# A change to a kernel

A Trainium2 kernel in raw Bass. Each change is traced through the code before it is run; then its result is given, and at the end why.

## The inputs

From the reference program:

~~~python
kernel_name = 'mk_seq_preln_d1_jaxref_r8_c82277'
_drawn_inputs = setup_inputs
def setup_inputs(seed: int=0):
    np.random.seed(seed)
    _w = jnp.asarray
    def _L0_attn_setup():
        import jax, jax.numpy as jnp
        import numpy as np
        D_ATT_IN = 128
        NUM_HEADS = 16
        D_Q = 64
        D_V = 64
        D_MODEL = 128
        def _trunc_normal(key, shape, std):
            return jax.random.truncated_normal(key, -3.0, 3.0, shape, dtype=jnp.float32) * std
        key = jax.random.key(seed)
        k_x, k_q, k_k, k_v, k_o = jax.random.split(key, 5)
        def init_w(k, out_f, in_f):
            s = np.sqrt(2.0 / (in_f + out_f))
            return _trunc_normal(k, (out_f, in_f), s)
        return {'in_features': jax.random.normal(k_x, (4, 256, D_ATT_IN), dtype=jnp.float32), 'w_q': init_w(k_q, NUM_HEADS * D_Q, D_ATT_IN), 'w_k': init_w(k_k, NUM_HEADS * D_Q, D_ATT_IN), 'w_v': init_w(k_v, NUM_HEADS * D_V, D_ATT_IN), 'w_o': init_w(k_o, D_MODEL, NUM_HEADS * D_V)}
    _L0_attn_in = _L0_attn_setup()
    def _L0_ffn_setup():
        import jax, jax.numpy as jnp
        import numpy as np
        E, K, D, H = (8, 2, 128, 256)
        B, S = (1, 128)
        def _grouped_swiglu(x_sorted, counts, w1, w2, w3):
            if hasattr(jax.lax, 'ragged_dot'):
                gs = counts.astype(jnp.int32)
                h = jax.nn.silu(jax.lax.ragged_dot(x_sorted, w1, gs)) * jax.lax.ragged_dot(x_sorted, w3, gs)
                return jax.lax.ragged_dot(h, w2, gs)
            pos = jnp.arange(x_sorted.shape[0])
            eid = jnp.searchsorted(jnp.cumsum(counts), pos, side='right')
            out = jnp.zeros((x_sorted.shape[0], w2.shape[-1]), x_sorted.dtype)
            for e in range(w1.shape[0]):
                xm = jnp.where((eid == e)[:, None], x_sorted, 0.0)
                he = jax.nn.silu(xm @ w1[e]) * (xm @ w3[e])
                out = out + he @ w2[e]
            return out
        key = jax.random.key(seed)
        k0, k1, k2, k3, k4 = jax.random.split(key, 5)
        sD = 1.0 / np.sqrt(D)
        sH = 1.0 / np.sqrt(H)
        return {'hidden_states': jax.random.normal(k0, (B, S, D), jnp.float32), 'gate_w': jax.random.normal(k1, (E, D), jnp.float32) * sD, 'w1': jax.random.normal(k2, (E, D, H), jnp.float32) * sD, 'w2': jax.random.normal(k3, (E, H, D), jnp.float32) * sH, 'w3': jax.random.normal(k4, (E, D, H), jnp.float32) * sD}
    _L0_ffn_in = _L0_ffn_setup()
    _d = {'L0_attn_in_features': _L0_attn_in['in_features'], 'L0_attn_w_q': _L0_attn_in['w_q'], 'L0_attn_w_k': _L0_attn_in['w_k'], 'L0_attn_w_v': _L0_attn_in['w_v'], 'L0_attn_w_o': _L0_attn_in['w_o'], 'L0_ffn_gate_w': _L0_ffn_in['gate_w'], 'L0_ffn_w1': _L0_ffn_in['w1'], 'L0_ffn_w2': _L0_ffn_in['w2'], 'L0_ffn_w3': _L0_ffn_in['w3']}
    _x0 = _d['L0_attn_in_features']
    _d['L0_attn_in_features'] = jax.random.normal(jax.random.fold_in(jax.random.key(seed), 1), (4, 1024, 128), dtype=_x0.dtype)
    del _x0
    return _d
def setup_inputs(seed=0):
    import zlib
    import numpy as np
    out = dict(_drawn_inputs(seed))
    spreads = {}
    factors = {}
    for name, (base, spread) in spreads.items():
        noise = np.random.default_rng([zlib.crc32(name.encode()), seed]).standard_normal(out[name].shape)
        drawn = base * np.exp(spread * noise) if base else spread * noise
        out[name] = jnp.asarray(drawn.astype(out[name].dtype))
    for name, factor in factors.items():
        out[name] = (out[name] * factor).astype(out[name].dtype)
    return out
~~~

## The kernel

This version passes the check below. Parts that the changes do not touch are left out, as marked.

~~~python
from contextlib import ExitStack
import numpy as np
import concourse.bass as bass
from concourse import mybir
P = 128
B, S, D = 4, 1024, 128
E, H, K = 8, 256, 2
F_ATT = 1024
EPS = 1e-5
N_TOK = B * S
QT = S // P
PAIR = 2
NU = PAIR * QT
N_TILES = B * QT
FC = F_ATT // P
GROUPS = [(a, 4) for a in range(0, N_TILES - 8, 4)] + [(N_TILES - 8, 8)]
MOST = max(n for _, n in GROUPS)
NG = len(GROUPS)
HEAD = 4
ROWS_RING = 16
GROUPS_OF = {a + n: gr for gr, (a, n) in enumerate(GROUPS) for n in range(GROUPS[gr][1])}
ROW = D + 4
COL_DEST, COL_W = D, D + 1
STRETCH = N_TOK + P
LANES = 8
MOST_TILES = (K * N_TOK + E * (P - 1)) // P
NT = -(-MOST_TILES // LANES) * LANES
SPARE = NT - K * N_TOK // P
HALF = 4
ROWS_HALF = K * P * sum(n for _, n in GROUPS[:HALF + 1])
NT0 = (ROWS_HALF - E * (P - 1)) // P // LANES * LANES
LISTS = [(0, NT0), (NT0, NT)]
N_PARTS = 5
M0 = NT0 // LANES
XS_ROWS = E * STRETCH + SPARE * P
YB_ROWS = K * N_TOK + (E + SPARE) * P
MASK = -3.0e38
IN_RANGE = "counts add up to K * N_TOK, and the expert number of a list entry is clamped to E - 1"
WIDE = 2 * H + H // P * D
LIST0 = 4
XT_LEAD, TV_LEAD, S_LEAD = 3, 2, 1
STAT1_LEAD, NORM1_LEAD, STAT1_GROUP = 9, 4, 4
PV_LAG, X1_LAG, NORM2_LAG, X2T_LAG, L_LAG, TOP_LAG = 1, 2, 3, 4, 5, 6
ROUTE_LAG, RANK_LAG, PLACE_LAG = 6, 7, 8
def build(nc, x, w_q, w_k, w_v, w_o, gate_w, w1, w2, w3, out):
    f32, bf16 = mybir.dt.float32, mybir.dt.bfloat16
    i32, u32 = mybir.dt.int32, mybir.dt.uint32
    ALU, ACT, AX = mybir.AluOpType, mybir.ActivationFunctionType, mybir.AxisListType
    ds = bass.ds
    xs = nc.dram_tensor("expert_rows", (XS_ROWS, ROW), f32, kind="Internal").ap()
    yb = nc.dram_tensor("choice_rows", (YB_ROWS, D), f32, kind="Internal").ap()
    ctx = ExitStack()
    with ctx:
        def sb(name, shape, dt=f32):
            return ctx.enter_context(nc.sbuf_tensor(name, shape, dt))
        def pb(name):
            return ctx.enter_context(nc.psum_tensor(name, [P, 512], f32))
        def sem(name):
            return ctx.enter_context(nc.semaphore(name))
        X = sb("X", [P, N_TILES, D])
        WB = sb("WB", [P, E * WIDE])
        WE = WB[:, :].rearrange("p (e h) -> p e h", e=E)
        wq_sb, wk_sb, wo_sb, wv_sb = (WB[:, n * F_ATT:(n + 1) * F_ATT] for n in range(4))
        wq_sb, wk_sb, wv_sb = (w.rearrange("p (c d) -> p c d", c=FC) for w in (wq_sb, wk_sb, wv_sb))
        woT = sb("woT", [P, FC, P])
        A_sb, M_sb = sb("A_sb", [P, P]), sb("M_sb", [P, P])
        gw_sb, gwT = sb("gw_sb", [E, D]), sb("gwT", [P, E])
        identf, identb = sb("identf", [P, P]), sb("identb", [P, P], bf16)
        maskb = sb("maskb", [P, P], bf16)
        before = sb("before", [P, P], bf16)
        onesb = sb("onesb", [P, P], bf16)
        halves = sb("halves", [P, STAT1_GROUP])
        iota8 = sb("iota8", [P, E])
        stretch0 = sb("stretch0", [P, E])
        dests = sb("dests", [P, B // PAIR, PAIR, QT, K])
        xn = sb("xn", [P, 4, D])
        XX = sb("XX", [P, N_TILES + 4, P])
        TL = sb("TL", [P, N_TILES + L_LAG + TV_LEAD, 2 * P + E])
        Pr = sb("Pr", [P, 2, S])
        PT = sb("PT", [P, 2, S])
        negmax, rowsum, rinv = (sb(n, [P, N_TILES]) for n in ("negmax", "rowsum", "rinv"))
        bn1, bn2 = sb("bn1", [P, N_TILES, 6]), sb("bn2", [P, N_TILES, 6])
        mv1, mv2 = sb("mv1", [P, N_TILES, 2]), sb("mv2", [P, N_TILES, 2])
        ve1, ve2 = sb("ve1", [P, N_TILES]), sb("ve2", [P, N_TILES])
        rstd1, rstd2 = sb("rstd1", [P, N_TILES]), sb("rstd2", [P, N_TILES])
        rows = sb("rows", [P, ROWS_RING, K, ROW])
        top, topi = sb("top", [P, N_TILES, 8]), sb("topi", [P, N_TILES, 8], u32)
        dlog, elog = sb("dlog", [P, N_TILES, 8]), sb("elog", [P, N_TILES, 8])
        esum, einv = sb("esum", [P, N_TILES]), sb("einv", [P, N_TILES])
        hot = sb("hot", [P, N_TILES, K, E], bf16)
# ... lines 91 to 98 left out
        taken = sb("taken", [1, 2, E + 1])
        new, jump, step = (sb(n, [1, 2, E]) for n in ("new", "jump", "step"))
        pad0 = sb("pad0", [1, E], i32)
        iotat = sb("iotat", [1, NT])
        past, pasts = sb("past", [1, NT, E]), sb("pasts", [1, NT, E])
        e_of, s_of, i_of, r_of = (sb(n, [1, NT]) for n in ("e_of", "s_of", "i_of", "r_of"))
        row0, wcol = sb("row0", [1, NT], i32), sb("wcol", [1, LIST0 + NT], i32)
        padrows = sb("padrows", [P, E + SPARE, ROW])
        xt = sb("xt", [P, LANES, ROW])
        xTs = sb("xTs", [P, 2, P])
        sil, g = sb("sil", [P, 2, H]), sb("g", [P, 2, H])
        gTs = sb("gTs", [P, 2, H])
        ysb, ydest = sb("ysb", [P, LANES, D]), sb("ydest", [P, LANES], u32)
        FIN = 4
        NF = N_TILES // FIN
        ZF = 4
        yf = XX[:, 0:ZF * K * FIN, :].rearrange("p (z k i) d -> p z k i d", z=ZF, k=K)
        pS = [ctx.enter_context(nc.psum_tensor(f"scores{i}", [P, 1024], f32)) for i in range(2)]
        pT, (pM, pO) = [pb("turned0"), pb("turned1")], [pb("mixed"), pb("weighed")]
        bank = [pS[0][:, 0:512], pS[0][:, 512:], pS[1][:, 0:512], pS[1][:, 512:], *pT, pM, pO]
        x_head, x_mid, x_tail = sem("x_head"), sem("x_mid"), sem("x_tail")
        wqk_in, wv_in, wo_in, gw_in, w_in = sem("wqk_in"), sem("wv_in"), sem("wo_in"), sem("gw_in"), sem("w_in")
        const0, ident_rdy, consts, pads_rdy = sem("const0"), sem("ident_rdy"), sem("consts"), sem("pads_rdy")
        A_mm, woT_mm, M_mm, gwT_mm = sem("A_mm"), sem("woT_mm"), sem("M_mm"), sem("gwT_mm")
        A_rdy, woT_rdy, M_rdy, gwT_rdy = sem("A_rdy"), sem("woT_rdy"), sem("M_rdy"), sem("gwT_rdy")
        bn1_rdy, mv1_rdy, ve1_rdy, rstd1_rdy = sem("bn1_rdy"), sem("mv1_rdy"), sem("ve1_rdy"), sem("rstd1_rdy")
        bn2_rdy, mv2_rdy, ve2_rdy, rstd2_rdy = sem("bn2_rdy"), sem("mv2_rdy"), sem("ve2_rdy"), sem("rstd2_rdy")
        xn_rdy, xx_mm, xx_ev, tl_mm, tl_ev = sem("xn_rdy"), sem("xx_mm"), sem("xx_ev"), sem("tl_mm"), sem("tl_ev")
        s_mm, max_rdy, p_rdy = sem("s_mm"), sem("max_rdy"), sem("p_rdy")
        pt_mm, pt_ev, pv_mm, rinv_rdy, x1_rdy = sem("pt_mm"), sem("pt_ev"), sem("pv_mm"), sem("rinv_rdy"), sem("x1_rdy")
        x2_rdy, top_rdy, topi_rdy = sem("x2_rdy"), sem("top_rdy"), sem("topi_rdy")
        dlog_rdy, elog_rdy, hot_rdy, chosen_rdy = sem("dlog_rdy"), sem("elog_rdy"), sem("hot_rdy"), sem("chosen_rdy")
        newc_rdy, seen_rdy, rank_mm, place_rdy, picked_rdy = sem("newc_rdy"), sem("seen_rdy"), sem("rank_mm"), sem("place_rdy"), sem("picked_rdy")
        esum_rdy, einv_rdy, row_rdy = sem("esum_rdy"), sem("einv_rdy"), sem("row_rdy")
        scattered = [sem(f"scattered{gr}") for gr in range(NG)]
        held = sem("held")
        listing, list_rdy, pad0_rdy, padded = sem("listing"), sem("list_rdy"), sem("pad0_rdy"), sem("padded")
        xt_in = [sem(f"xt_in{j}") for j in range(LANES)]
        y_out = [sem(f"y_out{j}") for j in range(LANES)]
        xT_mm, xT_rdy, h_mm, sil_rdy, g_rdy = sem("xT_mm"), sem("xT_rdy"), sem("h_mm"), sem("sil_rdy"), sem("g_rdy")
        gT_mm, gT_rdy, y_mm, y_rdy = sem("gT_mm"), sem("gT_rdy"), sem("y_mm"), sem("y_rdy")
        yf_in = [sem(f"yf_in{j}") for j in range(ZF)]
        sum0, sum1, out_done = sem("sum0"), sem("sum1"), sem("out_done")
        N_CONST, N_PADS, M_TILES = 6 + K, 10, NT // LANES
        def is_tile(u):
            return 0 <= u < N_TILES
        def blocks(u):
            return u % NU // PAIR + 1
        def keys_of(u):
            return u // NU * NU + u % PAIR, u
        def chunks(u):
            return sum(-(-blocks(v) // 4) for v in range(u))
        def token_tile(u):
            return u // NU * NU + (u % PAIR) * QT + u % NU // PAIR
        def group_at(s, lag):
            return next((gr for gr, (a, n) in enumerate(GROUPS) if a + n - 1 + lag == s), None)
        def wait(eng, semaphore, count):
            if count > 0:
                eng.wait_ge(semaphore, count)
        def has_xx(s):
            return is_tile(s + XT_LEAD) or is_tile(s - X2T_LAG)
        def has_tl(s):
            return is_tile(s + TV_LEAD) or is_tile(s - L_LAG)
        def n_xx(s):
            return sum(has_xx(z) for z in range(-XT_LEAD, s + 1))
        def n_tl(s):
            return sum(has_tl(z) for z in range(-TV_LEAD, s + 1))
        LAST_SLOT = N_TILES - 1 + PLACE_LAG
        assert LAST_SLOT + 1 - N_TILES == LANES
        FIRST_STORE = N_TILES + 3
        def product_bank(m, j):
            return pO if isinstance(m, int) and m == 0 else bank[6 + j % 2]
        block = ctx.enter_context(nc.Block())
        @block.sync
        def _(sp):
            xv = x.rearrange("b (i p) d -> p b i d", p=P)
            Xv = X[:, :, :].rearrange("p (b i) d -> p b i d", b=B)
            for b in range(PAIR):
                sp.dma_start(Xv[:, b, 0:HEAD, :], xv[:, b, 0:HEAD, :]).then_inc(x_head, 16)
            sp.dma_start(wq_sb, w_q.rearrange("(p c) i -> p c i", p=P)).then_inc(wqk_in, 16)
            sp.dma_start(wk_sb, w_k.rearrange("(p c) i -> p c i", p=P)).then_inc(wqk_in, 16)
            sp.dma_start(wo_sb, w_o).then_inc(wo_in, 16)
            sp.dma_start(wv_sb, w_v.rearrange("(p c) i -> p c i", p=P)).then_inc(wv_in, 16)
            sp.dma_start(gw_sb[:, :], gate_w).then_inc(gw_in, 16)
            for b in range(PAIR):
                sp.dma_start(Xv[:, b, HEAD:QT, :], xv[:, b, HEAD:QT, :]).then_inc(x_mid, 16)
            for b in range(PAIR, B):
                sp.dma_start(Xv[:, b, :, :], xv[:, b, :, :]).then_inc(x_tail, 16)
            sp.wait_ge(A_mm, 1)
            sp.wait_ge(M_mm, 1)
            sp.dma_start(WE[:, :, 0:H], w1.rearrange("e p h -> p e h")).then_inc(w_in, 16)
            sp.dma_start(WE[:, :, H:2 * H], w3.rearrange("e p h -> p e h")).then_inc(w_in, 16)
            for c in range(H // P):
                sp.dma_start(WE[:, :, 2 * H + c * D:2 * H + (c + 1) * D],
                             w2.rearrange("e (t p) d -> p t e d", p=P)[:, c]).then_inc(w_in, 16)
            sp.wait_ge(pads_rdy, N_PADS)
            sp.dma_start(xs[E * STRETCH:XS_ROWS, :].rearrange("(j p) c -> p j c", p=P),
                         padrows[:, E:, :]).then_inc(padded, 16)
            def load(m):
                _, firsts = nc.values_load_multi_w_load_instructions(
                    row0[0:1, ds(m * LANES, LANES)], engines=[sp.engine], min_val=0, max_val=XS_ROWS - P,
                    skip_runtime_bounds_check_because=IN_RANGE)
                for j, r in enumerate(firsts):
                    if not isinstance(m, int) or m >= 1:
                        sp.wait_ge(y_rdy, m * LANES + j - LANES + 1)
                    sp.dma_start(xt[:, j, :], xs[ds(r, P), :]).then_inc(xt_in[j], 16)
            def rows_of(groups):
                for gr in groups:
                    sp.wait_ge(scattered[gr], 16 * K * GROUPS[gr][1])
# ... lines 208 to 216 left out
            for e, r in enumerate(starts):
                sp.dma_start(xs[ds(r, P), :], padrows[:, e, :]).then_inc(padded, 16)
            load(M0 - 1)
            rows_of(range(HALF + 1, NG))
# ... lines 221 to 228 left out
            def fetch(c):
                for k in range(K):
                    sp.dma_start(yf[:, c % ZF, k, :, :], yv[:, k, c, :, :]).then_inc(yf_in[c % ZF], 16)
# ... lines 232 to 240 left out
        def _(pool):
            nc.gpsimd.memset(identf[:, :], 0.0).then_inc(const0, 1)
            pool.wait_ge(const0, 1)
            nc.gpsimd.affine_select(out=identf[:, :], in_=identf[:, :], compare_op=ALU.not_equal, fill=1.0,
                                    base=0, pattern=[[-1, P]], channel_multiplier=1).then_inc(ident_rdy, 1)
            nc.gpsimd.memset(halves[:, :], -0.5).then_inc(consts, 1)
            def rstd_1(u0):
                t = slice(u0, u0 + STAT1_GROUP)
                pool.wait_ge(mv1_rdy, u0 + STAT1_GROUP)
                nc.gpsimd.tensor_scalar_add(ve1[:, t], mv1[:, t, 1], EPS).then_inc(ve1_rdy, 1)
                pool.wait_ge(ve1_rdy, u0 // STAT1_GROUP + 1)
                nc.gpsimd.tensor_tensor(rstd1[:, t], ve1[:, t], halves[:, :], ALU.pow).then_inc(rstd1_rdy, 1)
            def rstd_2(u):
                pool.wait_ge(mv2_rdy, u + 1)
                nc.gpsimd.tensor_scalar_add(ve2[:, u:u + 1], mv2[:, u, 1:2], EPS).then_inc(ve2_rdy, 1)
                pool.wait_ge(ve2_rdy, u + 1)
                nc.gpsimd.tensor_tensor(rstd2[:, u:u + 1], ve2[:, u:u + 1], halves[:, 0:1],
                                        ALU.pow).then_inc(rstd2_rdy, 1)
            def more_constants():
                nc.gpsimd.memset(maskb[:, :], 0.0).then_inc(const0, 1)
                nc.gpsimd.memset(onesb[:, :], 1.0).then_inc(consts, 1)
                pool.wait_ge(const0, 2)
                pool.wait_ge(consts, 2)
                nc.gpsimd.affine_select(out=maskb[:, :], in_=maskb[:, :], compare_op=ALU.is_ge, fill=MASK,
                                        base=0, pattern=[[-1, P]], channel_multiplier=1).then_inc(consts, 1)
                nc.gpsimd.tensor_copy(identb[:, :], identf[:, :]).then_inc(consts, 1)
                nc.gpsimd.affine_select(out=before[:, :], in_=onesb[:, :], compare_op=ALU.is_gt, fill=0.0,
                                        base=0, pattern=[[1, P]], channel_multiplier=-1).then_inc(consts, 1)
                nc.gpsimd.memset(seen[:, 0, :], 0.0).then_inc(consts, 1)
                for k in range(K):
                    nc.gpsimd.iota(dests[:, :, :, :, k].bitcast(u32), [[NU * P, B // PAIR], [S, PAIR], [P, QT]],
                                   base=k * N_TOK, channel_multiplier=1).then_inc(consts, 1)
                nc.gpsimd.iota(iota8[:, :], [[1, E]], base=0, channel_multiplier=0,
                               allow_small_or_imprecise_dtypes=True).then_inc(pads_rdy, 1)
                nc.gpsimd.iota(stretch0[:, :], [[STRETCH, E]], base=0, channel_multiplier=0,
                               allow_small_or_imprecise_dtypes=True).then_inc(pads_rdy, 1)
                nc.gpsimd.iota(iotat[:, :], [[1, NT]], base=0, channel_multiplier=0,
                               allow_small_or_imprecise_dtypes=True).then_inc(pads_rdy, 1)
                nc.gpsimd.memset(zero8[:, :], 0.0).then_inc(pads_rdy, 1)
                nc.gpsimd.memset(cum[:, :, :], 0.0).then_inc(pads_rdy, 1)
                nc.gpsimd.memset(taken[:, :, :], 0.0).then_inc(pads_rdy, 1)
                nc.gpsimd.memset(wcol[:, 0:LIST0].bitcast(f32), 0.0).then_inc(pads_rdy, 1)
                nc.gpsimd.memset(rows[:, :, :, D:ROW], 0.0).then_inc(pads_rdy, 1)
                nc.gpsimd.memset(padrows[:, :, :], 0.0).then_inc(pads_rdy, 1)
                pool.wait_ge(pads_rdy, N_PADS - 1)
                nc.gpsimd.iota(padrows[:, :, COL_DEST].bitcast(u32), [[P, E + SPARE]], base=K * N_TOK,
                               channel_multiplier=1).then_inc(pads_rdy, 1)
            def scatter(gr, u, k):
                if (u, k) == (GROUPS[gr][0], 0):
                    pool.wait_ge(row_rdy, gr + 1)
                nc.gpsimd.indirect_dma_start(
                    xs, bass.IndirectOffsetOnAxis(ap=slots[:, u, k:k + 1], axis=0),
                    rows[:, u % ROWS_RING, k, :], None).then_inc(scattered[gr], 16)
            def store(m, j):
                pool.wait_ge(y_rdy, m * LANES + j + 1)
                if not isinstance(m, int):
                    pool.sem_inc(held, 1)
                nc.gpsimd.indirect_dma_start(
                    yb, bass.IndirectOffsetOnAxis(ap=ydest[:, j:j + 1], axis=0),
                    ysb[:, j, :], None).then_inc(y_out[j], 16)
            waiting, room = [], 0.0
            for s in range(-STAT1_LEAD, LAST_SLOT + 1):
                u = s + STAT1_LEAD
                if is_tile(u) and u % STAT1_GROUP == STAT1_GROUP - 1:
                    rstd_1(u - STAT1_GROUP + 1)
                if u == STAT1_GROUP - 1:
                    more_constants()
                if is_tile(s - X1_LAG):
                    rstd_2(s - X1_LAG)
                gr = group_at(s, PLACE_LAG)
                if gr is not None:
                    a, n = GROUPS[gr]
                    waiting += [(gr, v, k) for v in range(a, a + n) for k in range(K)]
                room = min(room + (0.55 * blocks(s) + 0.3 if is_tile(s) else 1.0 if s > 0 else 0.0), 3.0)
                while waiting and room >= 1:
                    scatter(*waiting.pop(0))
                    room -= 1
                if s >= FIRST_STORE:
                    store(0, s - FIRST_STORE)
# ... lines 320 to 327 left out
        def _(pe):
            mm = nc.tensor.matmul
            def transposes(s):
                if has_tl(s - 1):
                    pe.wait_ge(tl_ev, n_tl(s - 1))
                else:
                    wait(pe, xx_ev, n_xx(s - 1))
                gr = group_at(s - 1, RANK_LAG)
                if gr is not None:
                    pe.wait_ge(place_rdy, gr + 1)
                u, v = s + XT_LEAD, s - X2T_LAG
                if is_tile(u):
                    pe.wait_ge(xn_rdy, u + 1)
                    i = nc.tensor.transpose(pM[:, 0:P], xn[:, u % 4, :], identf[:, :])
                if is_tile(v):
                    pe.wait_ge(x2_rdy, v + 1)
                    i = nc.tensor.transpose(pM[:, P:2 * P], rows[:, v % ROWS_RING, 0, 0:D], identf[:, :])
                i.then_inc(xx_mm, 1)
            def scores(u):
                pe.wait_ge(tl_ev, n_tl(u - TV_LEAD))
                k0, w = keys_of(u)[0], blocks(u) * P
                for c in range(0, w, 512):
                    n = min(512, w - c) // P
                    first = k0 + PAIR * (c // P)
                    keys = XX[:, first:first + PAIR * (n - 1) + 1:PAIR, :]
                    mm(pS[u % 2][:, c:c + n * P], TL[:, u, 0:P], keys, start=True, stop=c + 512 < w)
                mm(pS[u % 2][:, w - P:w], identb[:, :], maskb[:, :], start=False, stop=True).then_inc(s_mm, 1)
            def projections(s):
                pe.wait_ge(xx_ev, n_xx(s))
# ... lines 357 to 368 left out
            def turn(u):
                pe.wait_ge(p_rdy, u + 1)
                for c in range(chunks(u + 1) - chunks(u)):
                    n = chunks(u) + c
                    wait(pe, pt_ev, n - 1)
                    for kt in range(4 * c, min(4 * c + 4, blocks(u))):
                        i = nc.tensor.transpose(pT[n % 2][:, kt % 4 * P:(kt % 4 + 1) * P],
                                                Pr[:, u % 2, kt * P:(kt + 1) * P], identf[:, :])
                    i.then_inc(pt_mm, 1)
            def ranks(gr):
# ... lines 379 to 382 left out
                R_ = pM[:, 0:n * E].rearrange("p (a e) -> p a e", a=n)
# ... lines 384 to 387 left out
                for b in range(n - 1):
                    mm(R_[:, b + 1:, :], onesb[:, :], chosen[:, a + b:a + b + 1, :].to_broadcast([P, n - 1 - b, E]),
                       start=False, stop=False)
                mm(R_, before[:, :], chosen[:, a:a + n, :], start=False, stop=True).then_inc(rank_mm, 1)
            def weigh(u):
                pe.wait_ge(pt_ev, chunks(u + 1))
                wait(pe, x1_rdy, u)
                for kt in range(blocks(u)):
                    i = mm(pO[:, 0:D], PT[:, u % 2, kt * P:(kt + 1) * P], TL[:, keys_of(u)[0] + PAIR * kt, P:2 * P],
                           start=kt == 0, stop=kt == blocks(u) - 1)
                i.then_inc(pv_mm, 1)
# ... lines 399 to 401 left out
            for c in range(FC):
                i = mm(pS[0][:, 0:P], wq_sb[:, c, :], wk_sb[:, c, :], start=c == 0, stop=c == FC - 1)
            i.then_inc(A_mm, 1)
            pe.wait_ge(wo_in, 16)
            wo_c = wo_sb.rearrange("p (q c) -> p c q", c=FC)
# ... lines 407 to 411 left out
            for c in range(FC):
                i = mm(pS[1][:, 0:P], wv_sb[:, c, :], woT[:, c, :], start=c == 0, stop=c == FC - 1)
            i.then_inc(M_mm, 1)
            pe.wait_ge(gw_in, 16)
            nc.tensor.transpose(pO[:, 0:E], gw_sb[:, :], identf[0:E, 0:E]).then_inc(gwT_mm, 1)
            pe.wait_ge(A_rdy, 1)
            pe.wait_ge(M_rdy, 1)
            pe.wait_ge(gwT_rdy, 1)
            pe.wait_ge(consts, N_CONST)
            def turn_x(m, j):
                pe.wait_ge(xt_in[j], 16 * (m + 1))
                nc.tensor.transpose(bank[j % 2][:, 0:P], xt[:, j, 0:D], identf[:, :]).then_inc(xT_mm, 1)
            def up(m, j, w):
                t = m * LANES + j
                pe.wait_ge(xT_rdy, t + 1)
                mm(bank[2 + j % 2], xTs[:, j % 2, :], WB[:, ds(w, 2 * H)], start=True, stop=True).then_inc(h_mm, 1)
            def turn_g(m, j):
                t = m * LANES + j
                pe.wait_ge(g_rdy, t + 1)
                for c in range(H // P):
                    i = nc.tensor.transpose(bank[4 + j % 2][:, c * P:(c + 1) * P], g[:, j % 2, c * P:(c + 1) * P],
                                            identf[:, :])
                i.then_inc(gT_mm, 1)
            def down(m, j, w):
                t = m * LANES + j
                pe.wait_ge(gT_rdy, t + 1)
                if isinstance(m, int) and m == 0:
                    wait(pe, y_rdy, t)
                    if t == 0:
                        pe.wait_ge(x1_rdy, N_TILES)
                for c in range(H // P):
                    i = mm(product_bank(m, j)[:, 0:D], gTs[:, j % 2, c * P:(c + 1) * P],
                           WB[:, ds(w + (2 * H + c * D), D)],
                           start=c == 0, stop=c == H // P - 1)
                i.then_inc(y_mm, 1)
            def weights_of(m):
                _, w = nc.values_load_multi_w_load_instructions(
                    wcol[0:1, ds(m * LANES, LIST0 + LANES)], engines=[pe.engine], min_val=0,
                    max_val=(E - 1) * WIDE, skip_runtime_bounds_check_because=IN_RANGE)
                return w
            def step(m, j, w):
                static, t = isinstance(m, int), m * LANES + j
                m_is_0 = static and m == 0
                up(m, j, w[LIST0 + j])
                if m_is_0 and has_xx(N_TILES + j):
                    transposes(N_TILES + j)
                if not static or t + 1 < NT:
                    turn_x(m + (j + 1) // LANES, (j + 1) % LANES)
                if not static or t >= 1:
                    turn_g(m + (j - 1) // LANES, (j - 1) % LANES)
                if m_is_0 and has_tl(N_TILES + j):
                    projections(N_TILES + j)
                if m_is_0 and group_at(N_TILES + j, RANK_LAG) is not None:
                    ranks(group_at(N_TILES + j, RANK_LAG))
                if not static or t >= 2:
                    down(m + (j - 2) // LANES, (j - 2) % LANES, w[LIST0 + j - 2])
            for s in range(-XT_LEAD, N_TILES):
# ... lines 469 to 474 left out
                if is_tile(s):
                    turn(s)
                if group_at(s, RANK_LAG) is not None:
                    ranks(group_at(s, RANK_LAG))
                if is_tile(s - PV_LAG):
                    weigh(s - PV_LAG)
            weigh(N_TILES - 1)
            pe.wait_ge(list_rdy, 1)
            w = weights_of(0)
            pe.wait_ge(w_in, 16 * (2 + H // P))
            turn_x(0, 0)
            for j in range(LANES):
                step(0, j, w)
            pe.wait_ge(place_rdy, NG)
            w = weights_of(1)
            for j in range(LANES):
                step(1, j, w)
            with pe.Fori(2, M0) as m:
                w = weights_of(m)
                for j in range(LANES):
                    step(m, j, w)
# ... lines 496 to 504 left out
            for j in range(LANES - 2, LANES):
                pe.wait_ge(y_rdy, NT - LANES + j - 1)
                down(M_TILES - 1, j, w[LIST0 + j])
        @block.scalar
        def _(act):
            copy = nc.scalar.activation
            def out_xx(s):
                u, v = s + XT_LEAD, s - X2T_LAG
                act.wait_ge(xx_mm, n_xx(s))
                to = [u] * is_tile(u) + [N_TILES + v % 4] * is_tile(v)
                lo = 0 if is_tile(u) else P
                copy(XX[:, to[0]:to[-1] + 1:max(to[-1] - to[0], 1), :],
                     pM[:, lo:lo + len(to) * P].rearrange("p (a b) -> p a b", b=P), ACT.Copy).then_inc(xx_ev, 1)
            def out_tl(s):
                act.wait_ge(tl_mm, n_tl(s))
                lo, hi = 0 if is_tile(s + TV_LEAD) else 2 * P, 2 * P + E if is_tile(s - L_LAG) else 2 * P
                copy(TL[:, s + TV_LEAD, lo:hi], pM[:, lo:hi], ACT.Copy).then_inc(tl_ev, 1)
            def out_pt(u):
                for c in range(chunks(u + 1) - chunks(u)):
                    n = chunks(u) + c
                    w = (min(4 * c + 4, blocks(u)) - 4 * c) * P
                    act.wait_ge(pt_mm, n + 1)
                    copy(PT[:, u % 2, 4 * c * P:4 * c * P + w], pT[n % 2][:, 0:w], ACT.Copy).then_inc(pt_ev, 1)
            def exps(u):
                w = blocks(u) * P
                act.wait_ge(max_rdy, u + 1)
                copy(Pr[:, u % 2, 0:w], pS[u % 2][:, 0:w], ACT.Exp, bias=negmax[:, u:u + 1], scale=1.0,
                     accum_out=rowsum[:, u:u + 1]).then_inc(p_rdy, 1)
            def silu(m, j):
                act.wait_ge(h_mm, m * LANES + j + 1)
                copy(sil[:, j % 2, :], bank[2 + j % 2][:, 0:H], ACT.Silu).then_inc(sil_rdy, 1)
            def out_g(m, j):
                act.wait_ge(gT_mm, m * LANES + j + 1)
                copy(gTs[:, j % 2, :], bank[4 + j % 2][:, 0:H], ACT.Copy).then_inc(gT_rdy, 1)
            def exp_logits(gr):
                a, n = GROUPS[gr]
                act.wait_ge(dlog_rdy, gr + 1)
                copy(elog[:, a:a + n, :], dlog[:, a:a + n, :], ACT.Exp).then_inc(elog_rdy, 1)
            for s in range(-XT_LEAD, LAST_SLOT + 1):
# ... lines 544 to 549 left out
                if s == -XT_LEAD:
                    act.wait_ge(A_mm, 1)
                    copy(A_sb[:, :], pS[0][:, 0:P], ACT.Copy, scale=float(F_ATT) ** -0.5).then_inc(A_rdy, 1)
                if has_tl(s):
                    out_tl(s)
# ... lines 555 to 566 left out
        def _(dve):
            v = nc.vector
            def stats1(u):
                v.bn_stats(bn1[:, u, :], X[:, token_tile(u), :]).then_inc(bn1_rdy, 1)
            def aggregate1(u):
                dve.wait_ge(bn1_rdy, u + 1)
                v.bn_aggr(mv1[:, u, :], bn1[:, u, :]).then_inc(mv1_rdy, 1)
            def norm1(u):
                dve.wait_ge(rstd1_rdy, u // STAT1_GROUP + 1)
                wait(dve, xx_mm, n_xx(u - 4 - XT_LEAD) if u >= 4 else 0)
                v.tensor_scalar(xn[:, u % 4, :], X[:, token_tile(u), :], mv1[:, u, 0:1], rstd1[:, u:u + 1],
                                ALU.subtract, ALU.mult).then_inc(xn_rdy, 1)
            def maximum(u):
                dve.wait_ge(s_mm, u + 1)
                v.tensor_reduce(negmax[:, u:u + 1], pS[u % 2][:, 0:blocks(u) * P], AX.X, ALU.max,
                                negate=True).then_inc(max_rdy, 1)
            def inverse(u):
                dve.wait_ge(p_rdy, u + 1)
                v.reciprocal(rinv[:, u:u + 1], rowsum[:, u:u + 1]).then_inc(rinv_rdy, 1)
            def attend(u):
                dve.wait_ge(rinv_rdy, u + 1)
                dve.wait_ge(pv_mm, u + 1)
                v.scalar_tensor_tensor(out=X[:, token_tile(u), :], in0=pO[:, 0:D], scalar=rinv[:, u:u + 1],
                                       in1=X[:, token_tile(u), :], op0=ALU.mult, op1=ALU.add).then_inc(x1_rdy, 1)
            def stats2(u):
                dve.wait_ge(x1_rdy, u + 1)
                v.bn_stats(bn2[:, u, :], X[:, token_tile(u), :]).then_inc(bn2_rdy, 1)
            def aggregate2(u):
                dve.wait_ge(bn2_rdy, u + 1)
                v.bn_aggr(mv2[:, u, :], bn2[:, u, :]).then_inc(mv2_rdy, 1)
            def norm2(u):
                dve.wait_ge(rstd2_rdy, u + 1)
                gr = GROUPS_OF.get(u - ROWS_RING)
                if gr is not None and u - ROWS_RING == GROUPS[gr][0]:
                    dve.wait_ge(scattered[gr], 16 * K * GROUPS[gr][1])
                v.tensor_scalar(rows[:, u % ROWS_RING, :, 0:D],
                                X[:, token_tile(u):token_tile(u) + 1, :].to_broadcast([P, K, D]),
                                mv2[:, u, 0:1], rstd2[:, u:u + 1], ALU.subtract, ALU.mult).then_inc(x2_rdy, 1)
            def top_values(u):
                dve.wait_ge(tl_ev, n_tl(u + L_LAG))
                v.max(top[:, u, :], TL[:, u + L_LAG + TV_LEAD, 2 * P:]).then_inc(top_rdy, 1)
            def top_experts(u):
                dve.wait_ge(top_rdy, u + 1)
                v.max_index(topi[:, u, :], top[:, u, :], TL[:, u + L_LAG + TV_LEAD, 2 * P:]).then_inc(topi_rdy, 1)
            def route(gr):
                a, n = GROUPS[gr]
# ... lines 613 to 617 left out
                v.tensor_tensor(dlog[:, t, :], top[:, t, :], top[:, t, 0:1].to_broadcast([P, n, 8]),
                                ALU.subtract).then_inc(dlog_rdy, 1)
                dve.wait_ge(hot_rdy, gr + 1)
                v.tensor_tensor(chosen[:, t, :], hot[:, t, 0, :], hot[:, t, 1, :], ALU.add).then_inc(chosen_rdy, 1)
# ... lines 622 to 627 left out
            def places(gr):
                a, n = GROUPS[gr]
                dve.wait_ge(rank_mm, gr + 1)
                if gr in (HALF, NG - 1):
                    link(v.tensor_copy(cnt[:, gr // (NG - 1), :], pM[0:1, n * E:(n + 1) * E]))
                v.tensor_tensor(place[:, a:a + n, :], pM[:, 0:n * E].rearrange("p (a e) -> p a e", a=n),
                                stretch0[:, :].unsqueeze(1).to_broadcast([P, n, E]), ALU.add).then_inc(place_rdy, 1)
# ... lines 635 to 657 left out
            def link(i):
                n_link[0] += 1
                i.then_inc(listing, 1)
                dve.wait_ge(listing, n_link[0])
            def list_tiles(l, part):
                t0, t1 = LISTS[l]
                n, t = t1 - t0, slice(t0, t1)
                if part == 0:
                    if l == 1:
                        v.tensor_tensor(pad0[:, :], cnt[:, l, :], stretch0[0:1, :], ALU.add).then_inc(pad0_rdy, 1)
                    link(v.tensor_scalar(cnti[:, l, :], cnt[:, l, :], float(l * (P - 1)), None, ALU.add))
                    link(v.tensor_scalar(ntiles[:, l, :], cnti[:, l, :], P.bit_length() - 1, None, ALU.logical_shift_right))
                    link(v.tensor_copy(ntf[:, l, :], ntiles[:, l, :]))
                elif part == 1:
                    link(v.tensor_tensor(new[:, l, :], ntf[:, l, :], taken[:, l, 0:E], ALU.subtract))
                    link(v.tensor_tensor_scan(cum[:, l, 1:], new[:, l, :], zero8[:, :], 0.0, ALU.add, ALU.add))
                    if l == 0:
                        link(v.tensor_scalar(cum[:, l, 1:], cum[:, l, 1:], float(n), None, ALU.min))
                        link(v.tensor_tensor(taken[:, 1, 0:E], cum[:, l, 1:], cum[:, l, 0:E], ALU.subtract))
                elif part == 2:
                    held_by_list = taken[:, 1, 0:E] if l == 0 else new[:, l, :]
                    v.tensor_tensor(past[:, t, :], cum[:, l, 1:].unsqueeze(1).to_broadcast([1, n, E]),
                                    iotat[:, 0:n].unsqueeze(2).to_broadcast([1, n, E]), ALU.is_le)
                    link(v.tensor_tensor(jump[:, l, :], taken[:, l, 1:], taken[:, l, 0:E], ALU.subtract))
                    link(v.tensor_tensor(step[:, l, :], jump[:, l, :], held_by_list, ALU.subtract))
                    link(v.tensor_tensor(pasts[:, t, :], past[:, t, :],
                                         step[:, l, :].unsqueeze(1).to_broadcast([1, n, E]), ALU.mult))
                elif part == 3:
                    v.tensor_reduce(e_of[:, t], past[:, t, :], AX.X, ALU.add)
                    link(v.tensor_reduce(s_of[:, t], pasts[:, t, :], AX.X, ALU.add))
                else:
                    v.tensor_scalar(wcol[:, LIST0 + t0:LIST0 + t1], e_of[:, t], float(E - 1), float(WIDE),
                                    ALU.min, ALU.mult)
                    link(v.scalar_tensor_tensor(out=i_of[:, t], in0=s_of[:, t], scalar=taken[:, l, 0:1],
                                                in1=iotat[:, 0:n], op0=ALU.add, op1=ALU.add))
                    link(v.tensor_scalar(r_of[:, t], i_of[:, t], float(P), None, ALU.mult))
                    v.scalar_tensor_tensor(out=row0[:, t], in0=e_of[:, t], scalar=float(STRETCH), in1=r_of[:, t],
                                           op0=ALU.mult, op1=ALU.add).then_inc(list_rdy, 1)
            def out_x(m, j):
                dve.wait_ge(xT_mm, m * LANES + j + 1)
                v.tensor_copy(xTs[:, j % 2, :], bank[j % 2][:, 0:P]).then_inc(xT_rdy, 1)
            def gated(m, j):
                dve.wait_ge(sil_rdy, m * LANES + j + 1)
                v.tensor_tensor(g[:, j % 2, :], sil[:, j % 2, :], bank[2 + j % 2][:, H:2 * H],
                                ALU.mult).then_inc(g_rdy, 1)
            def weighted(m, j):
                if not isinstance(m, int) or m >= 1:
                    dve.wait_ge(y_out[j], 16 * m)
                v.tensor_copy(ydest[:, j:j + 1], xt[:, j, COL_DEST:COL_DEST + 1].bitcast(u32))
                dve.wait_ge(y_mm, m * LANES + j + 1)
                v.tensor_scalar(ysb[:, j, :], product_bank(m, j)[:, 0:D], xt[:, j, COL_W:COL_W + 1], None,
                                ALU.mult).then_inc(y_rdy, 1)
            def tile_step(m, j):
                static = isinstance(m, int)
                if not static or m * LANES + j + 1 < NT:
                    out_x(m + (j + 1) // LANES, (j + 1) % LANES)
                gated(m, j)
                if not static or m * LANES + j >= 2:
                    weighted(m + (j - 2) // LANES, (j - 2) % LANES)
            for s in range(-STAT1_LEAD, LAST_SLOT + 1):
                u1, u2 = s + STAT1_LEAD, s - X1_LAG
                if group_at(s, PLACE_LAG) is not None:
                    places(group_at(s, PLACE_LAG))
                if is_tile(u2):
                    inverse(u2)
                if is_tile(u1):
                    if u1 == 0:
# ... lines 725 to 748 left out
                if s == -NORM1_LEAD:
                    for c in range(2):
                        dve.wait_ge(woT_mm, 4 * (c + 1))
                        v.tensor_copy(woT[:, 4 * c:4 * c + 4, :].rearrange("p c q -> p (c q)"),
                                      pT[c][:, :]).then_inc(woT_rdy, 1)
                    dve.wait_ge(M_mm, 1)
                    v.tensor_copy(M_sb[:, :], pS[1][:, 0:P]).then_inc(M_rdy, 1)
                    dve.wait_ge(gwT_mm, 1)
                    v.tensor_copy(gwT[:, :], pO[:, 0:E]).then_inc(gwT_rdy, 1)
                    dve.wait_ge(pads_rdy, N_PADS)
                if group_at(s, ROUTE_LAG) is not None:
                    route(group_at(s, ROUTE_LAG))
                if group_at(s, PLACE_LAG) is not None:
                    place_rows(group_at(s, PLACE_LAG))
                part = s - (GROUPS[HALF][0] + GROUPS[HALF][1] - 1 + PLACE_LAG)
                if 0 <= part < N_PARTS:
                    list_tiles(0, part)
                if s == N_TILES:
                    out_x(0, 0)
                if s >= N_TILES:
                    tile_step(0, s - N_TILES)
            for j in range(LANES):
                tile_step(1, j)
                if j < N_PARTS:
                    list_tiles(1, j)
            with dve.Fori(2, M_TILES - 1) as m:
                for j in range(LANES):
                    tile_step(m, j)
# ... lines 777 to 786 left out
_INS = ["L0_attn_in_features", "L0_attn_w_q", "L0_attn_w_k", "L0_attn_w_v", "L0_attn_w_o",
        "L0_ffn_gate_w", "L0_ffn_w1", "L0_ffn_w2", "L0_ffn_w3"]
_OUT = (B, S, D)
def kernel(**inputs):
# ... lines 791 to 794 left out
    for name in _INS:
        a = np.ascontiguousarray(inputs[name])
        arrays[name] = a
        args.append(nc.dram_tensor(name, a.shape, mybir.dt.from_np(a.dtype), kind="ExternalInput").ap())
    out = nc.dram_tensor("out", _OUT, mybir.dt.float32, kind="ExternalOutput").ap()
# ... lines 800 to 803 left out
~~~

## The check

Each version is built for the chip and then run in the instruction-level simulator with its race detector on. The run must end, and the outputs must be finite and agree with the reference within bounds. A version can fail by a data race, a semaphore race, a deadlock, NaN or inf, wrong values, a read of memory that it has not written, or a refusal by the build. The simulator fills memory that was never written with NaN and refuses most reads of bytes that still belong to an earlier tile. The race detector takes semaphore waits and drains, with what follows from them, as order. Queue order serves between TensorE's matmuls and transposes, except in the row-tile case below; on another engine it does not order a compute instruction's write after an earlier compute instruction's read, whatever the distance. It also counts as data races, when nothing orders them, two engines on one PSUM bank and 32-partition quadrant, reads included; two matmuls from different row tiles of one tiling mode into one bank and quadrant; and two Pool instructions in which different Q7 cores both read or both write the same 16 partitions, the cores being counted from each operand's start partition. A wait on an engine's compute instruction covers its earlier compute instructions. Most reads of SBUF or PSUM bytes last written under another tensor's name are refused, padding included.

## Change 1, to the kernel above

~~~diff
--- before.py
+++ after.py
@@ -36,7 +36,9 @@
 YB_ROWS = K * N_TOK + (E + SPARE) * P
 MASK = -3.0e38
 IN_RANGE = "counts add up to K * N_TOK, and the expert number of a list entry is clamped to E - 1"
-WIDE = 2 * H + H // P * D
+PARTS = 2
+WIDE = H // P * D
+UP = PARTS * 2 * H // WIDE
 LIST0 = 4
 XT_LEAD, TV_LEAD, S_LEAD = 3, 2, 1
 STAT1_LEAD, NORM1_LEAD, STAT1_GROUP = 9, 4, 4
@@ -44,6 +46,7 @@
 ROUTE_LAG, RANK_LAG, PLACE_LAG = 6, 7, 8
 def build(nc, x, w_q, w_k, w_v, w_o, gate_w, w1, w2, w3, out):
     f32, bf16 = mybir.dt.float32, mybir.dt.bfloat16
+    f32r = mybir.dt.float32r
     i32, u32 = mybir.dt.int32, mybir.dt.uint32
     ALU, ACT, AX = mybir.AluOpType, mybir.ActivationFunctionType, mybir.AxisListType
     ds = bass.ds
@@ -58,11 +61,9 @@
         def sem(name):
             return ctx.enter_context(nc.semaphore(name))
         X = sb("X", [P, N_TILES, D])
-        WB = sb("WB", [P, E * WIDE])
-        WE = WB[:, :].rearrange("p (e h) -> p e h", e=E)
-        wq_sb, wk_sb, wo_sb, wv_sb = (WB[:, n * F_ATT:(n + 1) * F_ATT] for n in range(4))
-        wq_sb, wk_sb, wv_sb = (w.rearrange("p (c d) -> p c d", c=FC) for w in (wq_sb, wk_sb, wv_sb))
-        woT = sb("woT", [P, FC, P])
+        W13 = sb("W13", [P, E * PARTS * 2 * H], f32r)
+        W13e = W13[:, :].rearrange("p (e s h) -> p e s h", e=E, s=PARTS)
+        w2_sb = sb("w2_sb", [P, E * H // P * D])
         A_sb, M_sb = sb("A_sb", [P, P]), sb("M_sb", [P, P])
         gw_sb, gwT = sb("gw_sb", [E, D]), sb("gwT", [P, E])
         identf, identb = sb("identf", [P, P]), sb("identb", [P, P], bf16)
@@ -76,8 +77,13 @@
         xn = sb("xn", [P, 4, D])
         XX = sb("XX", [P, N_TILES + 4, P])
         TL = sb("TL", [P, N_TILES + L_LAG + TV_LEAD, 2 * P + E])
+        first = (NU + L_LAG + TV_LEAD) * (2 * P + E)
+        TLf = TL[:, :, :].rearrange("p t c -> p (t c)")
+        wq_sb, wk_sb, wo_sb, wv_sb = (TLf[:, first + n * F_ATT:first + (n + 1) * F_ATT] for n in range(4))
+        wq_sb, wk_sb, wv_sb = (w.rearrange("p (c d) -> p c d", c=FC) for w in (wq_sb, wk_sb, wv_sb))
         Pr = sb("Pr", [P, 2, S])
         PT = sb("PT", [P, 2, S])
+        woT = PT[:, 0, 0:FC * P].rearrange("p (c q) -> p c q", c=FC)
         negmax, rowsum, rinv = (sb(n, [P, N_TILES]) for n in ("negmax", "rowsum", "rinv"))
         bn1, bn2 = sb("bn1", [P, N_TILES, 6]), sb("bn2", [P, N_TILES, 6])
         mv1, mv2 = sb("mv1", [P, N_TILES, 2]), sb("mv2", [P, N_TILES, 2])
@@ -105,10 +111,11 @@
         row0, wcol = sb("row0", [1, NT], i32), sb("wcol", [1, LIST0 + NT], i32)
         padrows = sb("padrows", [P, E + SPARE, ROW])
         xt = sb("xt", [P, LANES, ROW])
-        xTs = sb("xTs", [P, 2, P])
+        xTh, xTl = sb("xTh", [P, 2, P], f32r), sb("xTl", [P, 2, P], f32r)
         sil, g = sb("sil", [P, 2, H]), sb("g", [P, 2, H])
         gTs = sb("gTs", [P, 2, H])
         ysb, ydest = sb("ysb", [P, LANES, D]), sb("ydest", [P, LANES], u32)
+        w13_raw = ysb[:, :, :].rearrange("p (z a) d -> p z (a d)", z=2)
         FIN = 4
         NF = N_TILES // FIN
         ZF = 4
@@ -117,6 +124,7 @@
         pT, (pM, pO) = [pb("turned0"), pb("turned1")], [pb("mixed"), pb("weighed")]
         bank = [pS[0][:, 0:512], pS[0][:, 512:], pS[1][:, 0:512], pS[1][:, 512:], *pT, pM, pO]
         x_head, x_mid, x_tail = sem("x_head"), sem("x_mid"), sem("x_tail")
+        raw_in, split_hi, split_lo = sem("raw_in"), sem("split_hi"), sem("split_lo")
         wqk_in, wv_in, wo_in, gw_in, w_in = sem("wqk_in"), sem("wv_in"), sem("wo_in"), sem("gw_in"), sem("w_in")
         const0, ident_rdy, consts, pads_rdy = sem("const0"), sem("ident_rdy"), sem("consts"), sem("pads_rdy")
         A_mm, woT_mm, M_mm, gwT_mm = sem("A_mm"), sem("woT_mm"), sem("M_mm"), sem("gwT_mm")
@@ -135,6 +143,7 @@
         listing, list_rdy, pad0_rdy, padded = sem("listing"), sem("list_rdy"), sem("pad0_rdy"), sem("padded")
         xt_in = [sem(f"xt_in{j}") for j in range(LANES)]
         y_out = [sem(f"y_out{j}") for j in range(LANES)]
+        xTh_rdy = sem("xTh_rdy")
         xT_mm, xT_rdy, h_mm, sil_rdy, g_rdy = sem("xT_mm"), sem("xT_rdy"), sem("h_mm"), sem("sil_rdy"), sem("g_rdy")
         gT_mm, gT_rdy, y_mm, y_rdy = sem("gT_mm"), sem("gT_rdy"), sem("y_mm"), sem("y_rdy")
         yf_in = [sem(f"yf_in{j}") for j in range(ZF)]
@@ -184,13 +193,13 @@
                 sp.dma_start(Xv[:, b, HEAD:QT, :], xv[:, b, HEAD:QT, :]).then_inc(x_mid, 16)
             for b in range(PAIR, B):
                 sp.dma_start(Xv[:, b, :, :], xv[:, b, :, :]).then_inc(x_tail, 16)
-            sp.wait_ge(A_mm, 1)
-            sp.wait_ge(M_mm, 1)
-            sp.dma_start(WE[:, :, 0:H], w1.rearrange("e p h -> p e h")).then_inc(w_in, 16)
-            sp.dma_start(WE[:, :, H:2 * H], w3.rearrange("e p h -> p e h")).then_inc(w_in, 16)
-            for c in range(H // P):
-                sp.dma_start(WE[:, :, 2 * H + c * D:2 * H + (c + 1) * D],
-                             w2.rearrange("e (t p) d -> p t e d", p=P)[:, c]).then_inc(w_in, 16)
+            sp.dma_start(w2_sb[:, :].rearrange("p (e d) -> p e d", d=D),
+                         w2.rearrange("e (t p) d -> p (e t) d", p=P)).then_inc(w_in, 16)
+            for e in range(E):
+                if e >= 2:
+                    sp.wait_ge(split_lo, e - 1)
+                sp.dma_start(w13_raw[:, e % 2, 0:H], w1[e]).then_inc(raw_in, 16)
+                sp.dma_start(w13_raw[:, e % 2, H:2 * H], w3[e]).then_inc(raw_in, 16)
             sp.wait_ge(pads_rdy, N_PADS)
             sp.dma_start(xs[E * STRETCH:XS_ROWS, :].rearrange("(j p) c -> p j c", p=P),
                          padrows[:, E:, :]).then_inc(padded, 16)
@@ -298,6 +307,12 @@
                 nc.gpsimd.indirect_dma_start(
                     yb, bass.IndirectOffsetOnAxis(ap=ydest[:, j:j + 1], axis=0),
                     ysb[:, j, :], None).then_inc(y_out[j], 16)
+            def split(e):
+                pool.wait_ge(raw_in, 32 * (e + 1))
+                nc.gpsimd.tensor_copy(W13e[:, e, 0, :], w13_raw[:, e % 2, :]).then_inc(split_hi, 1)
+                pool.wait_ge(split_hi, e + 1)
+                nc.gpsimd.tensor_tensor(W13e[:, e, 1, :], w13_raw[:, e % 2, :], W13e[:, e, 0, :].bitcast(f32),
+                                        ALU.subtract).then_inc(split_lo, 1)
             waiting, room = [], 0.0
             for s in range(-STAT1_LEAD, LAST_SLOT + 1):
                 u = s + STAT1_LEAD
@@ -307,6 +322,8 @@
                     more_constants()
                 if is_tile(s - X1_LAG):
                     rstd_2(s - X1_LAG)
+                if s % 2 == 0 and 0 <= s < 2 * E:
+                    split(s // 2)
                 gr = group_at(s, PLACE_LAG)
                 if gr is not None:
                     a, n = GROUPS[gr]
@@ -424,7 +441,10 @@
             def up(m, j, w):
                 t = m * LANES + j
                 pe.wait_ge(xT_rdy, t + 1)
-                mm(bank[2 + j % 2], xTs[:, j % 2, :], WB[:, ds(w, 2 * H)], start=True, stop=True).then_inc(h_mm, 1)
+                hi, lo = W13[:, ds(w * UP, 2 * H)], W13[:, ds(w * UP + 2 * H, 2 * H)]
+                mm(bank[2 + j % 2], xTh[:, j % 2, :], hi, start=True, stop=False)
+                mm(bank[2 + j % 2], xTh[:, j % 2, :], lo, start=False, stop=False)
+                mm(bank[2 + j % 2], xTl[:, j % 2, :], hi, start=False, stop=True).then_inc(h_mm, 1)
             def turn_g(m, j):
                 t = m * LANES + j
                 pe.wait_ge(g_rdy, t + 1)
@@ -441,7 +461,7 @@
                         pe.wait_ge(x1_rdy, N_TILES)
                 for c in range(H // P):
                     i = mm(product_bank(m, j)[:, 0:D], gTs[:, j % 2, c * P:(c + 1) * P],
-                           WB[:, ds(w + (2 * H + c * D), D)],
+                           w2_sb[:, ds(w + c * D, D)],
                            start=c == 0, stop=c == H // P - 1)
                 i.then_inc(y_mm, 1)
             def weights_of(m):
@@ -455,8 +475,8 @@
                 up(m, j, w[LIST0 + j])
                 if m_is_0 and has_xx(N_TILES + j):
                     transposes(N_TILES + j)
-                if not static or t + 1 < NT:
-                    turn_x(m + (j + 1) // LANES, (j + 1) % LANES)
+                if not static or t + 2 < NT:
+                    turn_x(m + (j + 2) // LANES, (j + 2) % LANES)
                 if not static or t >= 1:
                     turn_g(m + (j - 1) // LANES, (j - 1) % LANES)
                 if m_is_0 and has_tl(N_TILES + j):
@@ -481,8 +501,10 @@
             weigh(N_TILES - 1)
             pe.wait_ge(list_rdy, 1)
             w = weights_of(0)
-            pe.wait_ge(w_in, 16 * (2 + H // P))
+            pe.wait_ge(w_in, 16)
+            pe.wait_ge(split_lo, E)
             turn_x(0, 0)
+            turn_x(0, 1)
             for j in range(LANES):
                 step(0, j, w)
             pe.wait_ge(place_rdy, NG)
@@ -695,7 +717,11 @@
                                            op0=ALU.mult, op1=ALU.add).then_inc(list_rdy, 1)
             def out_x(m, j):
                 dve.wait_ge(xT_mm, m * LANES + j + 1)
-                v.tensor_copy(xTs[:, j % 2, :], bank[j % 2][:, 0:P]).then_inc(xT_rdy, 1)
+                v.tensor_copy(xTh[:, j % 2, :], bank[j % 2][:, 0:P]).then_inc(xTh_rdy, 1)
+            def rest_x(m, j):
+                dve.wait_ge(xTh_rdy, m * LANES + j + 1)
+                v.tensor_tensor(xTl[:, j % 2, :], bank[j % 2][:, 0:P], xTh[:, j % 2, :].bitcast(f32),
+                                ALU.subtract).then_inc(xT_rdy, 1)
             def gated(m, j):
                 dve.wait_ge(sil_rdy, m * LANES + j + 1)
                 v.tensor_tensor(g[:, j % 2, :], sil[:, j % 2, :], bank[2 + j % 2][:, H:2 * H],
@@ -709,9 +735,12 @@
                                 ALU.mult).then_inc(y_rdy, 1)
             def tile_step(m, j):
                 static = isinstance(m, int)
-                if not static or m * LANES + j + 1 < NT:
-                    out_x(m + (j + 1) // LANES, (j + 1) % LANES)
+                two_on = (m + (j + 2) // LANES, (j + 2) % LANES)
+                if not static or m * LANES + j + 2 < NT:
+                    out_x(*two_on)
                 gated(m, j)
+                if not static or m * LANES + j + 2 < NT:
+                    rest_x(*two_on)
                 if not static or m * LANES + j >= 2:
                     weighted(m + (j - 2) // LANES, (j - 2) % LANES)
             for s in range(-STAT1_LEAD, LAST_SLOT + 1):
@@ -764,7 +793,9 @@
                 if 0 <= part < N_PARTS:
                     list_tiles(0, part)
                 if s == N_TILES:
-                    out_x(0, 0)
+                    for j in range(2):
+                        out_x(0, j)
+                        rest_x(0, j)
                 if s >= N_TILES:
                     tile_step(0, s - N_TILES)
             for j in range(LANES):
~~~

### Trace

1. Hunks, in order.
- Constants: `WIDE` becomes 256 and `UP` = 2·512/256 = 4. `f32r` is added.
- SBUF: `WB` and `woT` go; `W13` (f32r) and `w2_sb` come. The attention weights become views of `TL`, `woT` a view of `PT`, `w13_raw` a view of `ysb`. `xTs` becomes `xTh`/`xTl`.
- Semaphores: `raw_in`, `split_hi`, `split_lo`, `xTh_rdy`.
- SP: waits on `A_mm`, `M_mm` go; `w2` loads at once, `w1`/`w3` in eight staged rounds.
- Pool: `split(e)` at s = 0, 2, ..., 14.
- PE: three matmuls in `up`, a new index in `down`, `turn_x` two tiles ahead, waits on `w_in` 16 and `split_lo` 8.
- DVE: `out_x` plus `rest_x`, two tiles ahead.

2. Space. `W13` is 8·2·512·4 = 32768 B and `w2_sb` 8192 B, against 24576 B for `WB`. `woT` frees 4096 B and `xTh`/`xTl` add 1024 B net, so growth is 13312 B. The large printed tensors (`TL` 41184, `XX` 18432, `rows` 16896, `X` 16384, `Pr`+`PT` 16384, `padrows` 8448 and the rest) bring the total near 195 KiB of about 208 KiB. Lines 91 to 98 are left out, but the other uses of their names suggest small tensors. No overflow is shown.

3. Does the `TL` view fit, and is it free? `first` = 23·264 = 6072 and the end is 6072+4096 = 10168, below 39·264 = 10296. The first overwrite is slot 23, by `out_tl(21)`, which waits `tl_mm`. PE raises that long after its prologue read the weights, so the view is dead by then. The `first` inside `scores` is local, and the generators are unpacked at once.

4. `woT` occupies `PT[:, 0, 0:1024]`. DVE writes it, and PE reads it for M. The first `out_pt(0)` waits `pt_mm`, a later PE instruction, which orders ACT's write after those reads. The name is `PT` for writer and reader alike.

5. The removed waits on `A_mm` and `M_mm` protected `WB` from overwriting weights still in use. The new destinations, `w2_sb` and `ysb`, hold nothing early, so nothing else needs them.

6. Index arithmetic in `up` and `down`. A `wcol` entry is e·256. For e = 7, w·UP = 7168 = 7·1024; hi is 7168:7680 and lo 7680:8192, the exact end. `w2_sb` at w + c·128 gives 1792 and 1920, ending at 2048. The DRAM grouping `(e t)` merges because e's stride 32768 is 2·16384. The indices are right.

7. Operands. Pool works only in SBUF. `rest_x` has one PSUM and one SBUF tensor input. The matmuls pair f32r with f32r into one 512-column bank, with `start` only on the first. Hi·hi + hi·lo + lo·hi keeps close to full precision. Nothing illegal appears.

8. Two tiles ahead: can `turn_x(j+2)` overwrite bank j%2 too early? `up(j)` first waits `xT_rdy` ≥ t+1, raised by `rest_x`, after both DVE reads. For tile 2, `up(0)` waits 1, then `turn_x(0,2)` writes bank 0. DVE's `out_x(0,2)` waits `xT_mm` ≥ 3, raised after `up(0)` read `xTh[:,0]`. Middle tile 20 works alike with 21 and 23. At t = 69, tile 71 is turned; at 70, the test 72 < 72 fails on both engines. For the initial `turn_x(0,1)`, bank 1 was last used by unit 30, whose `p_rdy` PE has waited for. This closes with matched counts.

9. Does it deadlock? DVE's `out_x(0,0)` and `out_x(0,1)` need PE's two initial turns, which need `list_rdy` (part 4 at s = 31, before s = 32) and `load(0)`. `load` of tile t+2 needs `y_rdy` ≥ t−5, already reachable. SP's last staging wait, `split_lo` ≥ 6, is met by Pool at s = 10; the first scatter is at s = 11 and nothing printed before it needs SP's later work. The tails at 496 to 504 and 777 to 786 are left out. No cycle appears.

10. `ysb` reuse. DVE's first `weighted` write waits `y_mm`, after PE's `split_lo` ≥ 8, so Pool's reads come first. On Pool, `split_hi` is waited before `tensor_tensor` reads the hi part.

11. Does `raw_in` identify the round that landed? SP issues for e = 0 and e = 1, with no wait between them:
`sp.dma_start(w13_raw[:, e % 2, 0:H], w1[e]).then_inc(raw_in, 16)` and the same for `w3[e]`.
That is four DMAs and 64 increments possible in flight. Pool runs `pool.wait_ge(raw_in, 32 * (e + 1))`: for e = 0 the count is 32. Ten increments from each of `w1[0]`, `w3[0]` and two from `w1[1]`, ten from `w3[1]`, make 32 with round 0 incomplete. "DMA: Bandwidth & Descriptors" in the Trainium skill says completion is not FIFO per issuing engine, and that an intermediate total of two DMAs sharing a semaphore does not show that the earlier landed.

12. Does the staging wait close this? For e = 2, SP waits `split_lo` ≥ 1. That orders round 2 after split 0, but round 1 may still be in flight. Pool's wait for 64 can then be met by round 2's increments, total possible 96. The same holds for e = 3 to 6. At e = 7 the wait is 256, the full total, and sound. Nothing separates the parities; the existing code gives in-flight slots their own semaphores, as in `xt_in[j]` and `yf_in[c % ZF]`.

13. Could lateness save round 0? Pool reaches `split(0)` at s = 0, after `rstd` work whose inputs come from the `x_head` loads. None of those waits names `raw_in`, and completion of earlier DMAs proves nothing about later ones. Values would probably be right in a timed run; the ordering stays unproved.

14. Weighing. Space, indices, aliases and the two-ahead pipeline close. The remaining fault is `raw_in`: waits of 32 to 224 can be met by different DMA increments. The unordered read of `w13_raw` is its consequence, but the ambiguous wait comes first. Forecast: a semaphore race on `raw_in`.

Verdict before the run: it fails with a semaphore race (chance of passing: 16 in 100).

### Result

The version failed with a semaphore race.

~~~text
SemaphoreRace: Pool (I-543) waits for semaphore $103 raw_in >= 32, which can be met by SP (I-64) (incremented it to 16), SP (I-65) (incremented it to 32) and also by SP (I-66) (incremented it to 48), SP (I-67) (incremented it to 64): on hardware the wait may pass after either.
~~~

## Trying a fix

Step 11 found this fault: the message's Pool I-543 is `split(0)` waiting `raw_in` >= 32, and SP I-64 to I-67 are the four staging loads of rounds 0 and 1. Step 12 adds the later rounds. The repair must give each half of `w13_raw` its own semaphore.

~~~diff
--- before.py
+++ after.py
@@ -125,5 +125,6 @@
         bank = [pS[0][:, 0:512], pS[0][:, 512:], pS[1][:, 0:512], pS[1][:, 512:], *pT, pM, pO]
         x_head, x_mid, x_tail = sem("x_head"), sem("x_mid"), sem("x_tail")
-        raw_in, split_hi, split_lo = sem("raw_in"), sem("split_hi"), sem("split_lo")
+        raw_in = [sem(f"raw_in{z}") for z in range(2)]
+        split_hi, split_lo = sem("split_hi"), sem("split_lo")
         wqk_in, wv_in, wo_in, gw_in, w_in = sem("wqk_in"), sem("wv_in"), sem("wo_in"), sem("gw_in"), sem("w_in")
         const0, ident_rdy, consts, pads_rdy = sem("const0"), sem("ident_rdy"), sem("consts"), sem("pads_rdy")
@@ -199,6 +200,6 @@
                 if e >= 2:
                     sp.wait_ge(split_lo, e - 1)
-                sp.dma_start(w13_raw[:, e % 2, 0:H], w1[e]).then_inc(raw_in, 16)
-                sp.dma_start(w13_raw[:, e % 2, H:2 * H], w3[e]).then_inc(raw_in, 16)
+                sp.dma_start(w13_raw[:, e % 2, 0:H], w1[e]).then_inc(raw_in[e % 2], 16)
+                sp.dma_start(w13_raw[:, e % 2, H:2 * H], w3[e]).then_inc(raw_in[e % 2], 16)
             sp.wait_ge(pads_rdy, N_PADS)
             sp.dma_start(xs[E * STRETCH:XS_ROWS, :].rearrange("(j p) c -> p j c", p=P),
@@ -309,5 +310,5 @@
                     ysb[:, j, :], None).then_inc(y_out[j], 16)
             def split(e):
-                pool.wait_ge(raw_in, 32 * (e + 1))
+                pool.wait_ge(raw_in[e % 2], 32 * (e // 2 + 1))
                 nc.gpsimd.tensor_copy(W13e[:, e, 0, :], w13_raw[:, e % 2, :]).then_inc(split_hi, 1)
                 pool.wait_ge(split_hi, e + 1)
~~~

Each wait now needs every increment issued so far on its half: 32, 64, 96, then 128. Round e + 2 is issued only after `split_lo` reaches e + 1, hence after that wait. One more semaphore is used and no SBUF. The other risk is a fault hidden behind the first message, in the two-ahead pipeline or the left-out tails. The printed order of `rest_x` after `gated` keeps the `up` banks safe, so a pass is expected. Chance of passing: 86 in 100.

The patched version passed the check.

The run confirms that one semaphore for each half of `w13_raw` removes the reported race and that no other fault stops the check; the patched version was not run on a chip. The patch cures the fault. It adds no wait, so two staging rounds can still be in flight, and it gives up no part of the change. The word "must" before the patch is too strong: SP could instead keep the one `raw_in` and wait for `32 * e` on it before it issues round e, but then two rounds would never be in flight together. The forecast's risks, the two-ahead pipeline and the left-out tails, brought no failure.

## Why change 1 failed

The rule comes from the message and from the Trainium skill's "DMA: Bandwidth & Descriptors": a DMA's increments come separately from several engines, so a count is sound only if each increment that it leaves out is ordered after the wait or after the increments that it counts. In change 1 nothing orders round e + 1's increments after the wait for round e or after round e's increments. Before the change the wait on `w_in` for `16 * (2 + H // P)` took the full total of its four DMAs.

A chip could be harmed: `tensor_copy` and the subtraction could read a half-landed `w13_raw` and build wrong weights (not run).

The trace in hindsight. The forecast of a semaphore race on `raw_in` was right. Steps 11 and 12 decided it, and their conclusions hold. The numbers in step 11's example do not: the same skill page says that an increment lands only after every earlier write from its DMA engine, and the four loads, issued by one engine over 128 partitions each, are spread alike, so `w3[1]` cannot have ten increments while `w1[1]` has two. Eight engines done with all four loads and eight done with none also make 32, with round 0 incomplete. Step 2's total of about 195 KiB is an estimate over left-out lines, and step 9 leaves the tails unseen; step 13's "Values would probably be right in a timed run" is a guess that no run shows. The patched version keeps the layout, aliases, indices and two-ahead pipeline unchanged, so its pass settles the doubts about space and deadlock as far as the check goes.

To carry over. When staging loads through alternating buffer halves, look, for each wait, for increments on the semaphore that it does not count and that are ordered neither after the wait nor after the increments that it counts. If there are any, add that order, or give each half its own semaphore and check that the reuse wait keeps one round open per half.
